# A change to a kernel

A Trainium2 kernel in raw Bass. Each change is traced through the code before it is run; then its result is given, and at the end why.

## The inputs

From the reference program:

~~~python
kernel_name = 'mk_sandwich_d2_jaxref_r8_d1d54d'
~~~

The reference program's inputs, by name, type and shape:

~~~text
L0_attn_x: float32 [2, 512, 512]
L0_attn_w_qkv: float32 [1536, 512]
L0_attn_w_o: float32 [512, 1024]
L0_attn_qc1_w: float32 [1024, 64, 3]
L0_attn_qc1_b: float32 [1024]
L0_attn_qc2_w: float32 [1024, 1024, 3]
L0_attn_qc2_b: float32 [1024]
L0_attn_kc1_w: float32 [256, 64, 3]
L0_attn_kc1_b: float32 [256]
L0_attn_kc2_w: float32 [256, 256, 3]
L0_attn_kc2_b: float32 [256]
L0_attn_key_temp: float32 [1]
L0_ffn_gate_w: int32 [1376, 512]
L0_ffn_gate_s: float32 [1376, 1]
L0_ffn_up_w: int32 [1376, 512]
L0_ffn_up_s: float32 [1376, 1]
L0_ffn_down_w: int32 [512, 1376]
L0_ffn_down_s: float32 [512, 1]
L1_attn_in_proj_w: float32 [18560, 512]
L1_attn_conv_w: float32 [10240, 1, 4]
L1_attn_conv_b: float32 [10240]
L1_attn_dt_bias: float32 [128]
L1_attn_A_log: float32 [128]
L1_attn_D: float32 [128]
L1_attn_norm_w: float32 [8192]
L1_attn_out_proj_w: float32 [512, 8192]
L1_ffn_up: float32 [16, 32, 128]
L1_ffn_down: float32 [16, 128, 32]
L1_ffn_perm: int32 [512]
~~~

## The kernel

This version passes the check below. Parts that the changes do not touch are left out, as marked.

~~~python
from contextlib import ExitStack
import concourse.bass as bass
from concourse import mybir
ALU = mybir.AluOpType
ACT = mybir.ActivationFunctionType
AX = mybir.AxisListType
F32 = mybir.dt.float32
F32R = mybir.dt.float32r
BF16 = mybir.dt.bfloat16
I32 = mybir.dt.int32
P = 128
B, S, D = 2, 512, 512
NT = B * S // P
ZB = S // P
KD = D // P
BANK = 512
LN_EPS = 1e-5
H0, KV0, HD = 16, 4, 64
LAT, KVD = H0 * HD, KV0 * HD
QT, KVT = LAT // P, KVD // P
TAPS = 3
PADT = TAPS - 1
HF = BANK // HD
# ... lines 24 to 41 left out
        self.ps = ctx.enter_context(nc.psum_tensor("ps", [P, 8, BANK], F32))
        self.x = keep("x", [P, NT, D])
        self.ident = keep("ident", [P, P])
        self.half = keep("half", [P, P])
# ... lines 46 to 50 left out
    def sem(self, name):
        self.sems.append(self.nc.alloc_semaphore(name))
        return self.sems[-1]
# ... lines 54 to 67 left out
    for n, (a_hi, a_lo, b_hi, b_lo) in enumerate(terms):
        pe.matmul(out, a_hi, b_hi, start=(n == 0), stop=False)
        pe.matmul(out, a_hi, b_lo, start=False, stop=False)
        last = pe.matmul(out, a_lo, b_hi, start=False, stop=(n == len(terms) - 1))
    return last
def norm_vector(dve, core, s, normed, x_loaded=None, low=None):
# ... lines 74 to 100 left out
def norm_tensor(pe, core, s, normed, low_done=None):
# ... lines 102 to 109 left out
def norm_scalar(act, core, s, xt_of):
    for t in range(NT):
        act.wait_ge(s.turned, t + 1)
        act.activation(xt_of(t), core.ps[:, t % 2, :].rearrange("p (k n) -> p k n", k=KD), ACT.Copy).then_inc(s.xt, 1)
# ... lines 114 to 121 left out
def add_vector(dve, core, s, t, src, scaled):
    dve.bn_stats(core.stats[:, t, :], src).then_inc(s.stats, 1)
# ... lines 124 to 126 left out
    dve.tensor_scalar(core.vare[:, t:t + 1], core.mv[:, t, 1:2], LN_EPS, None, ALU.add).then_inc(s.vare, 1)
# ... lines 128 to 130 left out
    dve.tensor_scalar(scaled[:, t % 2, :], src, core.mv[:, t, 0:1], core.rstd[:, t:t + 1],
                      ALU.subtract, ALU.mult).then_inc(s.scaled, 1)
def add_pool(pool, core, s, t, scaled, at=None):
    at = t if at is None else at
    pool.wait_ge(s.vare, t + 1)
    pool.tensor_tensor(core.rstd[:, t:t + 1], core.vare[:, t:t + 1], core.half[:, 0:1], ALU.pow).then_inc(s.rstd, 1)
    pool.wait_ge(s.scaled, t + 1)
    pool.tensor_tensor(core.x[:, at, :], core.x[:, at, :], scaled[:, t % 2, :], ALU.add).then_inc(s.added, 1)
# ... lines 139 to 146 stand in the diff
        q_tok = keep("q_tok", [P, NT, H0, HD])
        k_tok = keep("k_tok", [P, NT, KV0, HD])
        v_tok = keep("v_tok", [P, NT, KVD])
        neg = keep("neg", [P, P])
# ... lines 151 to 160 stand in the diff
            q_flat = q_tok[:, :, :, :].rearrange("p t h d -> p (t h d)")
            xt = q_flat[:, 0:XTN].rearrange("p (k b n) -> p k b n", k=KD, b=B)
            w1 = q_flat[:, XTN:XTN + NA * TAPS * P].rearrange("p (m t o) -> p m t o", m=NA, t=TAPS)
# ... lines 164 to 166 left out
            wqkv = eb("wqkv", [P, KD, LAT + 2 * KVD])
            b1 = eb("b1", [P, NA])
            pre = eb("pre", [P, 2, B, PADT + S])
            normed = k_tok[:, 0:4, :, :].rearrange("p (i t) h d -> p i (t h d)", i=2)
# ... lines 171 to 177 stand in the diff
            wo_loaded = core.sem("a_wo_loaded")
            ln = NormSems(core, "a")
            pads_zero = core.sem("a_pads_zero")
# ... lines 181 to 185 left out
            c1_done = core.sem("a_c1_done")
            v_ready = core.sem("a_v_ready")
            v_done = core.sem("a_v_done")
            with nc.Block() as blk:
                @blk.sync
                def _(sp):
                    sp.dma_start(core.ident[:, :], c_ident).then_inc(ident_loaded, 16)
                    for i in range(NT // 2):
                        sp.dma_start(x[:, 2 * i:2 * i + 2, :],
                                     x_in[2 * i * P:(2 * i + 2) * P, :].rearrange("(t p) d -> p t d", p=P)).then_inc(x_loaded[i], 16)
                    sp.dma_start(wqkv[:, :, :], w_qkv.rearrange("(k p) o -> p k o", p=P)).then_inc(wqkv_loaded, 16)
                    sp.dma_start(b1[:, :], b_c1).then_inc(b1_loaded, 16)
# ... lines 198 to 204 stand in the diff
                @blk.gpsimd
                def _(pool):
# ... lines 207 to 213 stand in the diff
                @blk.vector
                def _(dve):
                    norm_vector(dve, core, ln, normed, x_loaded)
                    for m in range(NA):
                        which, first = (0, m == 0) if m < QT else (1, m == QT)
                        dve.wait_ge(pre_done, 2 * (m + 1))
                        acc = head_sum[:, which, :, :]
                        src = pre[:, m % 2, :, PADT:]
                        if first:
                            dve.tensor_copy(acc, src).then_inc(summed, 1)
                        else:
                            dve.wait_ge(summed, m)
                            dve.tensor_tensor(acc, acc, src, ALU.add).then_inc(summed, 1)
                    for t in range(NT):
                        dve.wait_ge(v_ready, t + 1)
                        dve.tensor_copy(v_tok[:, t, :], ps[:, 6 + t % 2, 0:KVD]).then_inc(v_done, 1)
                @blk.scalar
                def _(act):
# ... lines 232 to 242 stand in the diff
                            if m >= 2 and b == 0:
                                act.wait_ge(c1_ready, 2 * (m - 1))
                                act.wait_ge(summed, m - 1)
                            act.activation(pre[:, m % 2, b, PADT:], ps[:, (2 * m + b) % 4, :], ACT.Copy).then_inc(pre_done, 1)
# ... lines 247 to 250 left out
                def _(pe):
# ... lines 252 to 255 left out
                    pe.wait_ge(pads_zero, 4)
                    def conv1(m):
                        for b in range(B):
                            pe.wait_ge(pre_done, 2 * m + b + 1)
                            if m >= 1:
                                pe.wait_ge(c1_done, 2 * (m - 1) + b + 1)
# ... lines 262 to 277 left out
                    for t in range(NT):
                        b, z = divmod(t, ZB)
                        if t >= 2:
                            pe.wait_ge(v_done, t - 1)
                        for back in range(2):
                            for k in range(KD):
                                last = pe.matmul(ps[:, 6 + t % 2, back * P:(back + 1) * P],
                                                 xt[:, k, b, 1 - back + z * P:1 - back + (z + 1) * P],
                                                 wqkv[:, k, LAT + KVD + back * P:LAT + KVD + (back + 1) * P],
                                                 start=(k == 0), stop=(k == KD - 1))
# ... lines 288 to 310 stand in the diff
            ssc_done = core.sem("a_ssc_done")
            rn_done = core.sem("a_rn_done")
            rnt_done = core.sem("a_rnt_done")
# ... lines 314 to 425 stand in the diff
            GQ = H0 // KV0
            wo = sb("wo", [P, QT, D])
            k_twice = sb("k_twice", [P, NT, KV0, 2, HD])
            qt = sb("qt", [P, QT, B * S])
            kt = sb("kt", [P, KV0, B * S])
# ... lines 431 to 446 left out
            pt_ready = core.sem("a_pt_ready")
            pt_done = core.sem("a_pt_done")
# ... lines 449 to 454 stand in the diff
            NU = len(units)
            tiles_before = [0]
            for b, z, kv in units:
                tiles_before.append(tiles_before[-1] + z + 1)
            order = [b * ZB + z for b, z, kv in units if kv == 0]
            PV_BANK, OUT_BANK = 6, 7
            NW = QT // KV0
            LAG = 3
            with nc.Block() as blk:
# ... lines 464 to 469 stand in the diff
                        for j in range(TURNS):
                            n = t * TURNS + j
                            if n == TURNS - 1:
# ... lines 473 to 475 left out
                            for i in range(4):
                                if j < TURNS - 1:
                                    src = q_tok[:, t, 8 * j + 2 * i:8 * j + 2 * i + 2, :].rearrange("p h d -> p (h d)")
                                else:
                                    src = k_twice[:, t, i, :, :].rearrange("p e d -> p (e d)")
                                last = pe.transpose(ps[:, n % 4, i * P:(i + 1) * P], src, core.ident[:, :])
                            last.then_inc(turn_ready, 1)
                    pe.wait_ge(turn_done, NT * TURNS)
                    def scores(u):
                        b, z, kv = units[u]
                        wide = (z + 1) * P
                        for i in range(GQ):
                            h = kv * GQ + i
                            at = slice((h % 2) * HD, (h % 2 + 1) * HD)
                            if u >= 1:
                                pe.wait_ge(exp_done, (u - 1) * GQ + i + 1)
                            pe.matmul(ps[:, i, 0:wide], qt[at, h // 2, b * S + z * P:b * S + (z + 1) * P],
                                      kt[at, kv, b * S:b * S + wide], start=True, stop=True).then_inc(sc_ready, 1)
                    def turn(u):
# ... lines 495 to 515 left out
                    def project(n):
                        j, part = divmod(n, KV0)
                        t = order[j]
                        if part == 0:
                            pe.wait_ge(ot_done, 2 * KV0 * (j + 1))
# ... lines 521 to 529 left out
                    for u in range(NU + KV0 + LAG):
# ... lines 531 to 534 left out
                        if u >= KV0 + LAG:
                            project(u - KV0 - LAG)
                        if 1 <= u < NU + 1:
                            turn(u - 1)
                @blk.scalar
                def _(act):
# ... lines 541 to 547 stand in the diff
                        if u < NU:
                            b, z, kv = units[u]
                            wide = (z + 1) * P
                            for i in range(GQ):
# ... lines 552 to 556 left out
                                act.activation(prob[:, u % 2, i, 0:wide], ps[:, i, 0:wide], ACT.Exp,
                                               bias=nmax[:, u % 2, i:i + 1],
                                               accum_out=psum_row[:, u % 2, i:i + 1]).then_inc(exp_done, 1)
                        if u >= 1:
                            for k in range(units[u - 1][1] + 1):
# ... lines 562 to 565 left out
                                act.activation(prob_t[:, (u - 1) % 2, k, :, :],
                                               ps[:, 4 + n % 2, :].rearrange("p (i n) -> p i n", i=GQ), ACT.Copy).then_inc(pt_done, 1)
                @blk.vector
                def _(dve):
                    def top(u, i):
                        b, z, kv = units[u]
                        n = u * GQ + i
                        own = ps[:, i, z * P:(z + 1) * P]
# ... lines 574 to 594 left out
                    def add(j):
# ... lines 596 to 598 left out
                    for e in range(2):
                        dve.tensor_copy(k_twice[:, :, :, e, :], k_tok[:, :, :, :]).then_inc(twice_done, 1)
# ... lines 601 to 613 left out
                def _(pool):
                    for u in range(NU + KV0 + LAG):
                        if u < NU:
                            b, z, kv = units[u]
                            for i in range(GQ):
                                pool.wait_ge(rsum_done, u * GQ + i + 1)
                                p = prob[:, u % 2, i, 0:(z + 1) * P]
                                pool.tensor_tensor(p, p, rsum[:, u % 2, i:i + 1].to_broadcast([P, (z + 1) * P]),
# ... lines 622 to 627 stand in the diff
    with ExitStack() as inner:
        def sb(name, shape, dt=F32):
            return inner.enter_context(nc.sbuf_tensor(name, shape, dt))
        RING = 3
# ... lines 632 to 637 left out
        w_lo = sb("f_w_lo", [P, RING, 2, KD, P], F32R)
        wd_lo = sb("f_wd_lo", [P, FT, D], F32R)
        w_hi = sb("f_w_hi", [P, RING, 2, KD, P], F32R)
# ... lines 641 to 651 left out
        wd_loaded, scales_loaded, w_high, w_low, wd_high, wd_low = (core.sem("f_" + n) for n in (
# ... lines 653 to 658 left out
        with nc.Block() as blk:
            @blk.sync
            def _(sp):
# ... lines 662 to 674 left out
            def _(dve):
# ... lines 676 to 711 left out
            def _(pool):
                norm_pool(pool, core, ln)
                for t in range(NT):
                    add_pool(pool, core, ad, t, scaled)
            @blk.scalar
            def _(act):
# ... lines 718 to 742 left out
            def _(pe):
                norm_tensor(pe, core, ln, normed, xt_lo_done)
                pe.wait_ge(xt_lo_done, NT)
                for n in range(FT * B):
# ... lines 747 to 752 left out
                    cols = slice(b * S, (b + 1) * S)
# ... lines 754 to 766 left out
def state_space(core, w_conv_in, w_gate_in, w_dt, w_out1, chan_wb, dt_bias, a_log, norm_w, c_keep):
    nc, ps, x = core.nc, core.ps, core.x
# ... lines 769 to 773 left out
    with ExitStack() as outer:
# ... lines 775 to 781 left out
        with ExitStack() as inner:
            def sb(name, shape, dt=F32):
                return inner.enter_context(nc.sbuf_tensor(name, shape, dt))
# ... lines 785 to 825 left out
            with nc.Block() as blk:
# ... lines 827 to 844 left out
                def _(pool):
                    pool.memset(ones[:, :], 1.0).then_inc(ones_set, 1)
                    norm_pool(pool, core, ln)
# ... lines 848 to 895 left out
                def _(dve):
# ... lines 897 to 912 left out
                    TERMS = 6
# ... lines 914 to 955 left out
        with ExitStack() as inner:
            def sb(name, shape, dt=F32):
                return inner.enter_context(nc.sbuf_tensor(name, shape, dt))
            RING, MIXES, GATES, YS = 4, 6, 5, 3
# ... lines 960 to 1157 left out
                def turn(bb, i):
                    wait(pe, "feat_done", g, bb, i + 3)
                    if i == 0:
                        wait(pe, "cb_done", g, bb, 1)
                    else:
                        wait(pe, "state_done", g, bb, 2 * i)
                    for z in range(ZB):
                        last = pe.transpose(ps[:, SPARE_C, cols(z)], feat[:, i % RING, cols(z)], core.ident[:, :])
                    last.then_inc(s["hst_ready"], 1)
# ... lines 1167 to 1443 left out
                def square(bb, i):
                    wait(pool, "y_done", g, bb, i + 1)
                    if i == 0:
                        wait(pool, "sum_ready", g, bb, 0)
                    to = sq_sum[:, :] if i == 0 else sq[:, i % 2, :]
                    pool.tensor_tensor(to, y[:, y_at(g, bb, i), :], y[:, y_at(g, bb, i), :], ALU.mult).then_inc(s["sq_done"], 1)
                    if i >= 1:
                        wait(pool, "sq_done", g, bb, i + 1)
                        wait(pool, "sq_added", g, bb, i - 1)
                        pool.tensor_tensor(sq_sum[:, :], sq_sum[:, :], sq[:, i % 2, :], ALU.add).then_inc(s["sq_added"], 1)
# ... lines 1454 to 1487 left out
                def _(sp):
                    sp.dma_start(keep_ls[:, :], c_keep).then_inc(s["const_loaded"], 16)
                    groups(sp, loads)
                @blk.tensor
                def _(pe):
                    pe.wait_ge(s["ones_set"], 1)
                    groups(pe, on_tensor)
                @blk.scalar
                def _(act):
                    groups(act, on_scalar)
                @blk.vector
                def _(dve):
                    dve.wait_ge(s["const_loaded"], 16)
                    groups(dve, on_vector)
                @blk.gpsimd
                def _(pool):
                    pool.memset(ones[:, :], 1.0).then_inc(s["ones_set"], 1)
                    pool.memset(acc[:, :, :], 0.0).then_inc(s["acc_zero"], 1)
                    groups(pool, on_pool)
# ... lines 1507 to 1513 left out
                def _(sp):
                    sp.dma_start(x_old[:, :, :], x_saved).then_inc(x_back, 16)
# ... lines 1516 to 1533 left out
                def _(pool):
                    pool.wait_ge(ad.vare, 1)
                    pool.tensor_tensor(core.rstd[:, :], core.vare[:, :], core.half[:, 0:NT], ALU.pow).then_inc(ad.rstd, 1)
                    pool.wait_ge(x_back, 16)
                    for t in range(1, NT, 2):
                        pool.wait_ge(ad.scaled, t + 1)
                        pool.tensor_tensor(x[:, t, :], x_old[:, t, :], scaled[:, t, :], ALU.add).then_inc(ad.added, 1)
def head_mlp(core, w_up2, w_down2, perm, c_iota, out):
    nc, ps, x = core.nc, core.ps, core.x
# ... lines 1543 to 1545 left out
        def sb(name, shape, dt=F32):
            return inner.enter_context(nc.sbuf_tensor(name, shape, dt))
# ... lines 1548 to 1633 left out
                def measure(t):
                    dve.wait_ge(y_ready, t + 1)
                    dve.bn_stats(core.stats[:, t, :], ps[:, y_bank(t), :]).then_inc(ad.stats, 1)
                    dve.wait_ge(ad.stats, t + 1)
                    dve.bn_aggr(core.mv[:, t, :], core.stats[:, t, :]).then_inc(ad.aggr, 1)
                    dve.wait_ge(ad.aggr, t + 1)
                    dve.tensor_scalar(core.vare[:, t:t + 1], core.mv[:, t, 1:2], LN_EPS, None, ALU.add).then_inc(ad.vare, 1)
                def scale(t):
                    dve.wait_ge(ad.rstd, t + 1)
                    if t >= 2 and t - 2 not in LATE_OWN:
                        dve.wait_ge(ad.added, t - 2 - own_before(t - 2) + 1)
                    if t >= 2 and t - 2 in LATE_OWN:
                        dve.wait_ge(sum_own, own_before(t - 2) + 1)
                    dve.tensor_scalar(scaled[:, t % 2, :], ps[:, y_bank(t), :], core.mv[:, t, 0:1], core.rstd[:, t:t + 1],
                                      ALU.subtract, ALU.mult).then_inc(ad.scaled, 1)
                    if t in LATE_OWN:
                        dve.wait_ge(ad.scaled, t + 1)
                        dve.tensor_tensor(x[:, t, :], x[:, t, :], scaled[:, t % 2, :], ALU.add).then_inc(sum_own, 1)
# ... lines 1652 to 1678 left out
            def _(pool):
                norm_pool(pool, core, ln)
                for t in range(NT + 1):
                    if t < NT:
                        pool.wait_ge(ad.vare, t + 1)
                        pool.tensor_tensor(core.rstd[:, t:t + 1], core.vare[:, t:t + 1], core.half[:, 0:1],
                                           ALU.pow).then_inc(ad.rstd, 1)
                    if t >= 1 and t - 1 not in LATE_OWN:
                        pool.wait_ge(ad.scaled, t)
                        pool.tensor_tensor(x[:, t - 1, :], x[:, t - 1, :], scaled[:, (t - 1) % 2, :], ALU.add).then_inc(ad.added, 1)
# ... lines 1689 to 1715 left out
                def turn(t):
                    pe.wait_ge(ln.normed, t + 1)
                    if t >= 2:
                        pe.wait_ge(xt_lo_done, t - 1 if t <= HALF else t)
                    for k in range(KD):
                        last = pe.transpose(ps[:, turn_bank(t), k * P:(k + 1) * P], normed[:, t % 2, k * P:(k + 1) * P],
                                            core.ident[:, :])
                    last.then_inc(ln.turned, 1)
# ... lines 1724 to 1796 left out
    for name, src, tiles in (("w_c1q", "L0_attn_qc1_w", QT), ("w_c1k", "L0_attn_kc1_w", KVT)):
# ... lines 1798 to 1854 left out
        core = Core(nc, ctx)
# ... lines 1856 to 1877 left out
~~~

## The check

Each version is built for the chip and then run in the instruction-level simulator with its race detector on. The run must end, and the outputs must be finite and agree with the reference within bounds. A version can fail by a data race, a semaphore race, a deadlock, NaN or inf, wrong values, a read of memory that it has not written, or a refusal by the build. The simulator fills memory that was never written with NaN and refuses most reads of bytes that still belong to an earlier tile.

## Change 1, to the kernel above

~~~diff
--- before.py
+++ after.py
@@ -139,8 +139,9 @@
 def attention(core, x_in, w_qkv, w_o, w_c1q, w_c1k, b_c1, w_c2q, w_c2k, b_c2q, b_c2k, key_temp,
               c_ident, c_neg, c_sel, c_cos, c_sin):
     nc, ps, x = core.nc, core.ps, core.x
-    QCHUNKS = QT
     NA = QT + KVT
+    RAWS, WS, PAIRS, JT = 2, 3, S // 2, NT // 2
+    NI = 4 * QT
     with ExitStack() as outer:
         def keep(name, shape, dt=F32):
             return outer.enter_context(nc.sbuf_tensor(name, shape, dt))
@@ -151,10 +152,10 @@
         with ExitStack() as inner:
             def sb(name, shape, dt=F32):
                 return inner.enter_context(nc.sbuf_tensor(name, shape, dt))
-            q1 = sb("q1", [P, QT, B, PADT + S])
+            q1 = sb("q1", [P, QT, B, 2, 1 + S // 2])
             k1 = sb("k1", [P, KVT, B, PADT + S])
             head_sum = sb("head_sum", [P, 2, B, S])
-            w2 = sb("w2", [P, QCHUNKS, TAPS, BANK])
+            w2 = sb("w2", [P, RAWS, TAPS, BANK])
             w2k = sb("w2k", [P, KVT, TAPS, KVD])
             sel = sb("sel", [P, BANK + KVD])
             XTN = KD * B * (1 + S)
@@ -171,7 +172,7 @@
             x_loaded = [core.sem(f"a_x_loaded{i}") for i in range(NT // 2)]
             wqkv_loaded = core.sem("a_wqkv_loaded")
             w1_loaded = core.sem("a_w1_loaded")
-            w2_loaded = [core.sem(f"a_w2_loaded{c}") for c in range(QCHUNKS)]
+            w2_loaded = [core.sem(f"a_w2_loaded{i}") for i in range(RAWS)]
             small_loaded = core.sem("a_small_loaded")
             ident_loaded = core.sem("a_ident_loaded")
             b1_loaded = core.sem("a_b1_loaded")
@@ -198,7 +199,7 @@
                     sp.dma_start(w1[:, 0:QT, :, :], w_c1q.rearrange("m p t o -> p m t o")).then_inc(w1_loaded, 16)
                     sp.dma_start(w1[:, QT:NA, :, :], w_c1k.rearrange("m p t o -> p m t o")).then_inc(w1_loaded, 16)
                     sp.dma_start(sel[:, :], c_sel).then_inc(small_loaded, 16)
-                    for c in range(QCHUNKS):
+                    for c in range(RAWS):
                         sp.dma_start(w2[:, c, :, :], w_c2q[0, :, c * TAPS:(c + 1) * TAPS, :]).then_inc(w2_loaded[c], 16)
                     sp.dma_start(w2k[:, :, :, :], w_c2k.rearrange("k p t o -> p k t o")).then_inc(small_loaded, 16)
                     sp.dma_start(neg[:, :], c_neg).then_inc(small_loaded, 16)
@@ -207,7 +208,7 @@
                     pool.memset(core.half[:, :], -0.5).then_inc(half_set, 1)
                     pool.memset(xt[:, :, :, 0:1], 0.0).then_inc(pads_zero, 1)
                     pool.memset(pre[:, :, :, 0:PADT], 0.0).then_inc(pads_zero, 1)
-                    pool.memset(q1[:, :, :, 0:PADT], 0.0).then_inc(pads_zero, 1)
+                    pool.memset(q1[:, :, :, :, 0:1], 0.0).then_inc(pads_zero, 1)
                     pool.memset(k1[:, :, :, 0:PADT], 0.0).then_inc(pads_zero, 1)
                     pool.wait_ge(half_set, 1)
                     norm_pool(pool, core, ln)
@@ -232,11 +233,14 @@
                     norm_scalar(act, core, ln, lambda t: xt[:, :, t // ZB, 1 + (t % ZB) * P:1 + (t % ZB + 1) * P])
                     act.wait_ge(b1_loaded, 16)
                     def store_conv1(m):
-                        dst = q1[:, m] if m < QT else k1[:, m - QT]
                         for b in range(B):
                             act.wait_ge(c1_ready, 2 * m + b + 1)
-                            act.activation(dst[:, b, PADT:], ps[:, 4 + b, :], ACT.Identity,
-                                           bias=b1[:, m:m + 1]).then_inc(c1_done, 1)
+                            if m < QT:
+                                act.activation(q1[:, m, b, :, 1:], ps[:, 4 + b, :].rearrange("p (j e) -> p e j", e=2),
+                                               ACT.Identity, bias=b1[:, m:m + 1]).then_inc(c1_done, 1)
+                            else:
+                                act.activation(k1[:, m - QT, b, PADT:], ps[:, 4 + b, :], ACT.Identity,
+                                               bias=b1[:, m:m + 1]).then_inc(c1_done, 1)
                     for m in range(NA):
                         for b in range(B):
                             act.wait_ge(pre_ready, 2 * m + b + 1)
@@ -288,23 +292,33 @@
                         last.then_inc(v_ready, 1)
                     conv1(NA - 1)
             early.close()
-            cos = sb("cos", [P, ZB, HD // 2])
-            sin = sb("sin", [P, ZB, HD // 2])
+            cos = sb("cos", [P, 2, ZB, HD // 2])
+            sin = sb("sin", [P, 2, ZB, HD // 2])
             bq = sb("bq", [P, LAT])
             bk = sb("bk", [P, KVD])
             temp = sb("temp", [P, 1])
-            raw = sb("raw", [P, 2, HF, HD])
-            sq = sb("sq", [P, 2, HF, HD])
+            t_hi = sb("t_hi", [P, WS, 2, B, PAIRS], F32R)
+            t_lo = sb("t_lo", [P, WS, 2, B, PAIRS], F32R)
+            w_hi = sb("w_hi", [P, WS, 2, BANK], F32R)
+            w_lo = sb("w_lo", [P, WS, 2, BANK], F32R)
+            raw = sb("raw", [P, 2, KV0, HD])
+            sq = sb("sq", [P, HF, HD])
             unit = sb("unit", [P, 2, HF, HD])
-            rot = sb("rot", [P, 2, 4, HF, HD // 2])
-            ss = sb("ss", [P, 2, HF])
-            ssc = sb("ssc", [P, 2, HF])
-            rn = sb("rn", [P, 2, HF])
-            rnt = sb("rnt", [P, 2, HF])
+            rot = sb("rot", [P, 4, HF, HD // 2])
+            ss = sb("ss", [P, HF])
+            ssc = sb("ssc", [P, HF])
+            rn = sb("rn", [P, HF])
+            rnt = sb("rnt", [P, HF])
+            x_flat = x[:, :, :].rearrange("p t d -> p (t d)")
+            ends = x_flat[:, 0:2 * BANK].rearrange("p (i n) -> p i n", i=2)
+            mixed = x_flat[:, 2 * BANK:6 * BANK].rearrange("p (i k n) -> p i k n", i=2, k=2)
+            t_raw = x_flat[:, 6 * BANK:8 * BANK].rearrange("p (k b n) -> p k b n", k=2, b=B)
             rope_loaded = core.sem("a_rope_loaded")
-            w2b_loaded = [core.sem(f"a_w2b_loaded{c}") for c in range(QCHUNKS)]
+            bias_twice = core.sem("a_bias_twice")
+            ends_done, mixed_done, w_high, w_low, t_one, t_two, t_high, t_low, item_done, pass_ready, early_done, part_done, final_done = (
+                core.sem("a_" + name) for name in ("ends_done", "mixed_done", "w_high", "w_low", "t_one", "t_two", "t_high", "t_low",
+                                                   "item_done", "pass_ready", "early_done", "part_done", "final_done"))
             c2_ready = core.sem("a_c2_ready")
-            chunk_read = core.sem("a_chunk_read")
             raw_done = core.sem("a_raw_done")
             sq_done = core.sem("a_sq_done")
             ss_done = core.sem("a_ss_done")
@@ -314,112 +328,287 @@
             unit_done = core.sem("a_unit_done")
             rot_done = core.sem("a_rot_done")
             rope_done = core.sem("a_rope_done")
-            units = [("k", 0, t) for t in range(NT)] + [("q", n, t) for n in range(2) for t in range(NT)]
+            NK = NT
+            units = [("k", 0, t, 0) for t in range(NT)] + [("q", n, j, e) for n in range(2) for j in range(JT) for e in range(2)]
+            INNER = 2 * QT
+            def inner_item(r):
+                return r < INNER
+            def tile_of(j, e):
+                return j // 2 * ZB + j % 2 * 2 + e
+            def part(n, j, e):
+                return q_tok[:, tile_of(j, e), n * HF:(n + 1) * HF, :].rearrange("p h d -> p (h d)")
+            def pass_of(r):
+                return r // QT, r // QT % 2, r % QT
+            def wait_pass(eng, p, j):
+                if p < 2 and j == JT - 1:
+                    eng.wait_ge(item_done, (p + 1) * QT)
+                else:
+                    eng.wait_ge(pass_ready, (JT - 1) * min(p, 2) + JT * max(p - 2, 0) + j + 1)
+            START = 2
+            ROPE_AT = 3 * QT + 2
+            TAIL = WS
+            def schedule(prepare, rope_k, evict, rope_q):
+                for r in range(START):
+                    prepare(r)
+                rope_k()
+                for r in range(START, ROPE_AT + 2 * JT):
+                    if r < NI:
+                        prepare(r)
+                    if r % QT == 1 and QT < r < NI:
+                        for j in range(JT):
+                            evict(r // QT - 1, j)
+                    if r >= ROPE_AT:
+                        rope_q(r - ROPE_AT)
+                for j in range(JT):
+                    evict(3, j)
+                    for e in range(2):
+                        rope_q(2 * JT + 2 * j + e)
+                rope_q(4 * JT)
             with nc.Block() as blk:
                 @blk.sync
                 def _(sp):
-                    sp.dma_start(cos[:, :, :], c_cos.rearrange("(z p) j -> p z j", p=P)).then_inc(rope_loaded, 16)
-                    sp.dma_start(sin[:, :, :], c_sin.rearrange("(z p) j -> p z j", p=P)).then_inc(rope_loaded, 16)
+                    with nc.allow_non_contiguous_dma(reason="rope tables, once"):
+                        for table, src in ((cos, c_cos), (sin, c_sin)):
+                            sp.dma_start(table[:, 0, :, :], src.rearrange("(z p) j -> p z j", p=P)).then_inc(rope_loaded, 16)
+                            sp.dma_start(table[:, 1, :, :].rearrange("p (z e) j -> p z (e j)", e=2),
+                                         src.rearrange("(z p e) j -> p z (e j)", p=P, e=2)).then_inc(rope_loaded, 16)
                     sp.dma_start(bk[:, :], b_c2k.partition_broadcast(P)).then_inc(rope_loaded, 16)
                     sp.dma_start(bq[:, :], b_c2q.partition_broadcast(P)).then_inc(rope_loaded, 16)
                     sp.dma_start(temp[:, :], key_temp.partition_broadcast(P)).then_inc(rope_loaded, 16)
-                    for c in range(QCHUNKS):
-                        sp.wait_ge(chunk_read, c + 1)
-                        sp.dma_start(w2[:, c, :, :], w_c2q[1, :, c * TAPS:(c + 1) * TAPS, :]).then_inc(w2b_loaded[c], 16)
+                    for r in range(RAWS, NI):
+                        p, n, c = pass_of(r)
+                        if inner_item(r - RAWS):
+                            sp.wait_ge(mixed_done, 2 * (r - RAWS + 1))
+                        else:
+                            sp.wait_ge(w_low, r - RAWS + 1)
+                        taps = w_c2q[n, :, c * TAPS:(c + 1) * TAPS, :]
+                        if inner_item(r):
+                            sp.dma_start(w2[:, r % RAWS, :, :], taps).then_inc(w2_loaded[r % RAWS], 16)
+                        else:
+                            sp.dma_start(w2[:, r % RAWS, 0:TAPS:2, :], taps[:, 0:TAPS:2, :]).then_inc(w2_loaded[r % RAWS], 16)
                 @blk.tensor
                 def _(pe):
                     pe.wait_ge(small_loaded, 48)
-                    for u, (kind, n, t) in enumerate(units):
-                        b, z = divmod(t, ZB)
+                    for u in range(NK):
+                        b, z = divmod(u, ZB)
                         if u >= 4:
                             pe.wait_ge(raw_done, u - 3)
-                        bank = u % 4
-                        src, tiles, wide = (k1, KVT, KVD) if kind == "k" else (q1, QT, BANK)
-                        dst = ps[:, bank, 0:wide]
-                        for c in range(tiles):
-                            if kind == "q" and t == 0:
-                                pe.wait_ge((w2_loaded, w2b_loaded)[n][c], 16)
+                        dst = ps[:, u % 4, 0:KVD]
+                        for c in range(KVT):
                             for tap in range(TAPS):
-                                w = w2k[:, c, tap, :] if kind == "k" else w2[:, c, tap, :]
-                                mm = pe.matmul(dst, src[:, c, b, z * P + tap:(z + 1) * P + tap], w,
-                                               start=(c == 0 and tap == 0), stop=False)
-                            if kind == "q" and n == 0 and t == NT - 1:
-                                mm.then_inc(chunk_read, 1)
-                        other = head_sum[:, 1 if kind == "q" else 0, b, z * P:(z + 1) * P]
-                        pe.matmul(dst, other, sel[:, BANK:] if kind == "k" else sel[:, 0:BANK],
+                                pe.matmul(dst, k1[:, c, b, z * P + tap:(z + 1) * P + tap], w2k[:, c, tap, :],
+                                          start=(c == 0 and tap == 0), stop=False)
+                        pe.matmul(dst, head_sum[:, 0, b, z * P:(z + 1) * P], sel[:, BANK:],
                                   start=False, stop=True).then_inc(c2_ready, 1)
+                    def item(r, tiles):
+                        p, n, c = pass_of(r)
+                        closing = not inner_item(r)
+                        pe.wait_ge(w_low, r + 1)
+                        pe.wait_ge(t_low, r + 1)
+                        for j in tiles:
+                            b, half = divmod(j, 2)
+                            cols = slice(half * P, (half + 1) * P)
+                            if c == 0 and p == 0 and j == 0:
+                                pe.wait_ge(raw_done, NK)
+                            if c == 0 and 1 <= p <= 2:
+                                pe.wait_ge(part_done, 2 * (JT * (p - 1) + j + 1))
+                            if c == 0 and p == 3:
+                                pe.wait_ge(final_done, 2 * (j + 1))
+                            for kind in range(2):
+                                dst = ps[:, 2 * j + kind, :]
+                                a_hi, a_lo = t_hi[:, r % WS, kind, b, cols], t_lo[:, r % WS, kind, b, cols]
+                                pe.matmul(dst, a_hi, w_hi[:, r % WS, kind, :], start=(c == 0), stop=False)
+                                pe.matmul(dst, a_hi, w_lo[:, r % WS, kind, :], start=False, stop=False)
+                                last = pe.matmul(dst, a_lo, w_hi[:, r % WS, kind, :], start=False,
+                                                 stop=(c == QT - 1 and not closing))
+                            if j == JT - 1:
+                                last.then_inc(item_done, 1)
+                            elif c == QT - 1 and not closing:
+                                last.then_inc(pass_ready, 1)
+                            if c == QT - 1 and closing:
+                                for e in range(2):
+                                    tokens = head_sum[:, 1, b, half * 2 * P + e:(half + 1) * 2 * P:2]
+                                    last = pe.matmul(ps[:, 2 * j + e, :], tokens, sel[:, 0:BANK], start=False, stop=True)
+                                last.then_inc(pass_ready, 1)
+                    for r in range(NI - TAIL):
+                        item(r, range(JT))
+                    for j in range(JT):
+                        for r in range(NI - TAIL, NI):
+                            item(r, [j])
                 @blk.vector
                 def _(dve):
-                    dve.wait_ge(rope_loaded, 80)
+                    def prepare(r):
+                        p, n, c = pass_of(r)
+                        even, odd = q1[:, c, :, 0, :], q1[:, c, :, 1, :]
+                        if r >= 1:
+                            dve.wait_ge(t_low, r)
+                        if inner_item(r):
+                            dve.tensor_tensor(t_raw[:, 0, :, :], odd[:, :, 0:PAIRS], even[:, :, 1:], ALU.add).then_inc(t_one, 1)
+                            dve.wait_ge(ends_done, r + 1)
+                            if r >= 2:
+                                dve.wait_ge(w_low, r - 1)
+                            for kind, op in ((0, ALU.add), (1, ALU.subtract)):
+                                dve.tensor_tensor(mixed[:, r % 2, kind, :], ends[:, r % 2, :], w2[:, r % RAWS, 1, :],
+                                                  op).then_inc(mixed_done, 1)
+                            src = mixed[:, r % 2, :, :]
+                        else:
+                            dve.tensor_tensor(t_raw[:, 0, :, :], even[:, :, 0:PAIRS], even[:, :, 1:], ALU.subtract).then_inc(t_one, 1)
+                            src = w2[:, r % RAWS, 0:TAPS:2, :]
+                        dve.wait_ge(w_high, r + 1)
+                        dve.tensor_tensor(w_lo[:, r % WS, :, :], src, w_hi[:, r % WS, :, :].bitcast(F32),
+                                          ALU.subtract).then_inc(w_low, 1)
+                    def evict(p, j):
+                        n = p % 2
+                        wait_pass(dve, p, j)
+                        if p < 2:
+                            both = unit[:, j % 2, :, :].rearrange("p h d -> p (h d)")
+                            dve.tensor_tensor(both, ps[:, 2 * j, :], bq[:, n * BANK:(n + 1) * BANK], ALU.add).then_inc(early_done, 1)
+                            dve.wait_ge(early_done, JT * p + j + 1)
+                            dve.tensor_tensor(part(n, j, 0), both, ps[:, 2 * j + 1, :], ALU.add).then_inc(part_done, 1)
+                            dve.tensor_tensor(part(n, j, 1), both, ps[:, 2 * j + 1, :], ALU.subtract).then_inc(part_done, 1)
+                        else:
+                            for e in range(2):
+                                dve.scalar_tensor_tensor(out=part(n, j, e), in0=part(n, j, e), scalar=0.5, in1=ps[:, 2 * j + e, :],
+                                                         op0=ALU.mult, op1=ALU.add).then_inc(final_done, 1)
                     def first(u):
-                        kind, n, t = units[u]
-                        heads = KV0 if kind == "k" else HF
-                        bias = bk[:, :] if kind == "k" else bq[:, n * BANK:(n + 1) * BANK]
-                        r = raw[:, u % 2, 0:heads, :]
                         dve.wait_ge(c2_ready, u + 1)
                         if u >= 2:
                             dve.wait_ge(sq_done, u - 1)
-                        dve.tensor_tensor(r.rearrange("p h d -> p (h d)"), ps[:, u % 4, 0:heads * HD], bias,
+                        dve.tensor_tensor(raw[:, u % 2, :, :].rearrange("p h d -> p (h d)"), ps[:, u % 4, 0:KVD], bk[:, :],
                                           ALU.add).then_inc(raw_done, 1)
-                    def second(u):
-                        kind, n, t = units[u]
+                    def measure(u):
+                        kind, n, t, e = units[u]
                         heads = KV0 if kind == "k" else HF
                         dve.wait_ge(sq_done, u + 1)
-                        dve.tensor_reduce(ss[:, u % 2, 0:heads], sq[:, u % 2, 0:heads, :], AX.X, ALU.add).then_inc(ss_done, 1)
+                        if u >= 1:
+                            dve.wait_ge(ssc_done, u)
+                        dve.tensor_reduce(ss[:, 0:heads], sq[:, 0:heads, :], AX.X, ALU.add).then_inc(ss_done, 1)
                         dve.wait_ge(ss_done, u + 1)
-                        dve.tensor_scalar(ssc[:, u % 2, 0:heads], ss[:, u % 2, 0:heads], 1e-24,
-                                          1.0 if kind == "k" else float(HD), ALU.max, ALU.mult).then_inc(ssc_done, 1)
+                        if u >= 1:
+                            dve.wait_ge(rn_done, u)
+                        dve.tensor_scalar(ssc[:, 0:heads], ss[:, 0:heads], 1e-24, 1.0 if kind == "k" else float(HD),
+                                          ALU.max, ALU.mult).then_inc(ssc_done, 1)
+                    def scale(u):
+                        kind, n, t, e = units[u]
+                        heads = KV0 if kind == "k" else HF
                         dve.wait_ge(rn_done, u + 1)
-                        dve.tensor_scalar(rnt[:, u % 2, 0:heads], rn[:, u % 2, 0:heads],
-                                          temp[:, 0:1] if kind == "k" else 1.0, None, ALU.mult).then_inc(rnt_done, 1)
-                        dve.wait_ge(rnt_done, u + 1)
+                        if kind == "k":
+                            dve.tensor_scalar(rnt[:, 0:heads], rn[:, 0:heads], temp[:, 0:1], None, ALU.mult).then_inc(rnt_done, 1)
+                            dve.wait_ge(rnt_done, u + 1)
+                            src, by = raw[:, u % 2, :, :], rnt
+                        else:
+                            src, by = q_tok[:, tile_of(t, e), n * HF:(n + 1) * HF, :], rn
                         if u >= 2:
                             dve.wait_ge(rot_done, 4 * (u - 1))
-                        dve.tensor_tensor(unit[:, u % 2, 0:heads, :], raw[:, u % 2, 0:heads, :],
-                                          rnt[:, u % 2, 0:heads].unsqueeze(2).to_broadcast([P, heads, HD]),
+                        dve.tensor_tensor(unit[:, u % 2, 0:heads, :], src, by[:, 0:heads].unsqueeze(2).to_broadcast([P, heads, HD]),
                                           ALU.mult).then_inc(unit_done, 1)
-                    def third(u):
-                        kind, n, t = units[u]
+                    def turn(u):
+                        kind, n, t, e = units[u]
                         heads = KV0 if kind == "k" else HF
-                        r = rot[:, u % 2, :, 0:heads, :]
+                        dst = k_tok[:, t, :, :] if kind == "k" else q_tok[:, tile_of(t, e), n * HF:(n + 1) * HF, :]
                         dve.wait_ge(rot_done, 4 * (u + 1))
-                        for part, op in ((0, ALU.subtract), (1, ALU.add)):
-                            at = slice(part * HD // 2, (part + 1) * HD // 2)
-                            if kind == "k":
-                                dve.tensor_tensor(k_tok[:, t, :, at], r[:, 2 * part], r[:, 2 * part + 1],
-                                                  op).then_inc(rope_done, 1)
-                            else:
-                                dve.tensor_tensor(q_tok[:, t, n * HF:(n + 1) * HF, at], r[:, 2 * part],
-                                                  r[:, 2 * part + 1], op).then_inc(rope_done, 1)
-                    for u in range(len(units) + 1):
-                        if u < len(units):
-                            first(u)
+                        dve.wait_ge(unit_done, u + 1)
+                        for half, op in ((0, ALU.subtract), (1, ALU.add)):
+                            dve.tensor_tensor(dst[:, :, half * HD // 2:(half + 1) * HD // 2], rot[:, 2 * half, 0:heads, :],
+                                              rot[:, 2 * half + 1, 0:heads, :], op).then_inc(rope_done, 1)
+                    def rope_k():
+                        dve.wait_ge(rope_loaded, 16 * 7)
+                        for u in range(NK + 1):
+                            if u < NK:
+                                first(u)
+                                measure(u)
+                            if u >= 1:
+                                turn(u - 1)
+                            if u < NK:
+                                scale(u)
+                        dve.wait_ge(bias_twice, 1)
+                    def rope_q(v):
+                        u = NK + v
+                        if v < 4 * JT:
+                            measure(u)
+                        if v >= 1:
+                            turn(u - 1)
+                        if v < 4 * JT:
+                            scale(u)
+                    schedule(prepare, rope_k, evict, rope_q)
+                @blk.scalar
+                def _(act):
+                    def prepare(r):
+                        p, n, c = pass_of(r)
+                        if r >= WS:
+                            act.wait_ge(item_done, r - WS + 1)
+                        act.wait_ge(t_one, r + 1)
+                        act.wait_ge(t_two, r + 1)
+                        act.activation(t_hi[:, r % WS, :, :, :], t_raw[:, :, :, :], ACT.Copy).then_inc(t_high, 1)
+                        if inner_item(r):
+                            act.wait_ge(mixed_done, 2 * (r + 1))
+                            act.activation(w_hi[:, r % WS, :, :], mixed[:, r % 2, :, :], ACT.Copy).then_inc(w_high, 1)
+                        else:
+                            act.wait_ge(w2_loaded[r % RAWS], 16 * (r // RAWS + 1))
+                            act.activation(w_hi[:, r % WS, :, :], w2[:, r % RAWS, 0:TAPS:2, :], ACT.Copy).then_inc(w_high, 1)
+                    def square(u):
+                        kind, n, t, e = units[u]
+                        if kind == "k":
+                            heads, src = KV0, raw[:, u % 2, :, :]
+                            act.wait_ge(raw_done, u + 1)
+                        else:
+                            heads, src = HF, q_tok[:, tile_of(t, e), n * HF:(n + 1) * HF, :]
+                            act.wait_ge(final_done, u - NK + 1)
                         if u >= 1:
-                            third(u - 1)
-                        if u < len(units):
-                            second(u)
+                            act.wait_ge(ss_done, u)
+                        act.activation(sq[:, 0:heads, :], src, ACT.Square).then_inc(sq_done, 1)
+                    def rope_k():
+                        for u in range(NK):
+                            square(u)
+                        act.wait_ge(rope_loaded, 16 * 7)
+                        act.activation(bq[:, :], bq[:, :], ACT.Copy, scale=2.0).then_inc(bias_twice, 1)
+                    def rope_q(v):
+                        if v < 4 * JT:
+                            square(NK + v)
+                    schedule(prepare, rope_k, lambda p, j: None, rope_q)
                 @blk.gpsimd
                 def _(pool):
-                    pool.wait_ge(rope_loaded, 80)
-                    for u, (kind, n, t) in enumerate(units):
+                    def prepare(r):
+                        p, n, c = pass_of(r)
+                        even, odd = q1[:, c, :, 0, :], q1[:, c, :, 1, :]
+                        if inner_item(r):
+                            pool.wait_ge(w2_loaded[r % RAWS], 16 * (r // RAWS + 1))
+                            if r >= 2:
+                                pool.wait_ge(mixed_done, 2 * (r - 1))
+                            pool.tensor_tensor(ends[:, r % 2, :], w2[:, r % RAWS, 0, :], w2[:, r % RAWS, 2, :], ALU.add).then_inc(ends_done, 1)
+                        if r >= 1:
+                            pool.wait_ge(t_low, r)
+                        if inner_item(r):
+                            pool.tensor_tensor(t_raw[:, 1, :, :], even[:, :, 1:], odd[:, :, 0:PAIRS], ALU.subtract).then_inc(t_two, 1)
+                        else:
+                            pool.tensor_tensor(t_raw[:, 1, :, :], odd[:, :, 1:], odd[:, :, 0:PAIRS], ALU.subtract).then_inc(t_two, 1)
+                        pool.wait_ge(t_high, r + 1)
+                        pool.tensor_tensor(t_lo[:, r % WS, :, :, :], t_raw[:, :, :, :], t_hi[:, r % WS, :, :, :].bitcast(F32),
+                                           ALU.subtract).then_inc(t_low, 1)
+                    def rope(u):
+                        kind, n, t, e = units[u]
                         heads = KV0 if kind == "k" else HF
-                        r = raw[:, u % 2, 0:heads, :]
-                        pool.wait_ge(raw_done, u + 1)
-                        if u >= 2:
-                            pool.wait_ge(ss_done, u - 1)
-                        pool.tensor_tensor(sq[:, u % 2, 0:heads, :], r, r, ALU.mult).then_inc(sq_done, 1)
                         pool.wait_ge(ssc_done, u + 1)
-                        pool.tensor_tensor(rn[:, u % 2, 0:heads], ssc[:, u % 2, 0:heads], core.half[:, 0:heads],
-                                           ALU.pow).then_inc(rn_done, 1)
+                        if u >= 1:
+                            pool.wait_ge(unit_done, u)
+                        pool.tensor_tensor(rn[:, 0:heads], ssc[:, 0:heads], core.half[:, 0:heads], ALU.pow).then_inc(rn_done, 1)
                         pool.wait_ge(unit_done, u + 1)
-                        if u >= 2:
-                            pool.wait_ge(rope_done, 2 * (u - 1))
+                        if u >= 1:
+                            pool.wait_ge(rope_done, 2 * u)
                         pair = unit[:, u % 2, 0:heads, :].rearrange("p h (j e) -> p h j e", e=2)
-                        z = t % ZB
-                        for i, (e, table) in enumerate(((0, cos), (1, sin), (0, sin), (1, cos))):
-                            pool.tensor_tensor(rot[:, u % 2, i, 0:heads, :], pair[:, :, :, e],
-                                               table[:, z:z + 1, :].to_broadcast([P, heads, HD // 2]),
+                        which, z = (0, t % ZB) if kind == "k" else (1, t % 2 * 2 + e)
+                        for i, (side, table) in enumerate(((0, cos), (1, sin), (0, sin), (1, cos))):
+                            pool.tensor_tensor(rot[:, i, 0:heads, :], pair[:, :, :, side],
+                                               table[:, which, z:z + 1, :].to_broadcast([P, heads, HD // 2]),
                                                ALU.mult).then_inc(rot_done, 1)
+                    def rope_k():
+                        pool.wait_ge(rope_loaded, 16 * 7)
+                        for u in range(NK):
+                            rope(u)
+                    def rope_q(v):
+                        if v < 4 * JT:
+                            rope(NK + v)
+                    schedule(prepare, rope_k, lambda p, j: None, rope_q)
         with ExitStack() as inner:
             def sb(name, shape, dt=F32):
                 return inner.enter_context(nc.sbuf_tensor(name, shape, dt))
@@ -449,6 +638,7 @@
             pv_ready = core.sem("a_pv_ready")
             ot_done = core.sem("a_ot_done")
             wo_ready = core.sem("a_wo_ready")
+            x_back = core.sem("a_x_back")
             ad = AddSems(core, "a_add")
             TURNS = (QT + KV0) // 4
             units = [(b, z, kv) for b in range(B) for z in reversed(range(ZB)) for kv in range(KV0)]
@@ -464,6 +654,7 @@
                 @blk.sync
                 def _(sp):
                     sp.dma_start(wo[:, :, :], w_o.rearrange("(k p) o -> p k o", p=P)).then_inc(wo_loaded, 16)
+                    sp.dma_start(x[:, :, :], x_in.rearrange("(t p) d -> p t d", p=P)).then_inc(x_back, 16)
                 @blk.tensor
                 def _(pe):
                     for t in range(NT):
@@ -541,7 +732,8 @@
                     for t in range(NT):
                         for j in range(TURNS):
                             n = t * TURNS + j
-                            dst = qt[:, 4 * j:4 * j + 4, t * P:(t + 1) * P] if j < TURNS - 1 else kt[:, :, t * P:(t + 1) * P]
+                            at = t // 2 * 2 * P + t % 2
+                            dst = qt[:, 4 * j:4 * j + 4, at:at + 2 * P - 1:2] if j < TURNS - 1 else kt[:, :, t * P:(t + 1) * P]
                             act.wait_ge(turn_ready, n + 1)
                             act.activation(dst, ps[:, n % 4, :].rearrange("p (i n) -> p i n", i=4), ACT.Copy).then_inc(turn_done, 1)
                     for u in range(NU + 1):
@@ -622,6 +814,8 @@
                                                    ALU.mult).then_inc(prob_done, 1)
                         if u >= KV0 + LAG and (u - KV0 - LAG) % KV0 == KV0 - 1:
                             j = (u - KV0 - LAG) // KV0
+                            if j == 0:
+                                pool.wait_ge(x_back, 16)
                             add_pool(pool, core, ad, j, scaled, order[j])
 def feed_forward(core, w_gate, w_up, w_down, s_gate, s_up, s_down):
     nc, ps, x = core.nc, core.ps, core.x
~~~

### Trace

1. Hunks in order.
 - Constants: RAWS=2, WS=3, PAIRS=256, JT=4, NI=32; QCHUNKS goes.
 - `q1` becomes [P,8,2,2,257], split by token parity; `w2` shrinks to 2 slots; `w2_loaded` has 2 semaphores.
 - Block 1: two w2 DMAs, a new q1 pad memset, a deinterleaving `store_conv1`.
 - Block 2: new F32R `t_hi/t_lo/w_hi/w_lo`, single-buffered `sq/rot/ss/ssc/rn/rnt`, scratch `ends/mixed/t_raw` over `x`, 13 named semaphores and `bias_twice`, and a new schedule on PE, DVE, ACT, Pool and SP.
 - Block 3: `x` reloaded under `x_back`, a strided `qt` write, and a Pool wait.

2. Algebra. With index 1+j in each parity, E=x[2j], Em=x[2j-2], Om=x[2j-1], O=x[2j+1].
 - The inner passes give A=(Om+E)(w0+w2+w1) and B=(E-Om)(w0+w2-w1). A+B=2(E(w0+w2)+Om·w1) and A-B=2(Om(w0+w2)+E·w1).
 - The outer passes add (Em-E)w0 in bank 2j and (O-Om)w2 in bank 2j+1.
 - The sums are Em·w0+Om·w1+E·w2 and Om·w0+E·w1+O·w2, which is the three-tap convolution.
 - Bias: `bq` is doubled by ACT, then `scalar=0.5` halves it back. The head sum is added once, in closing passes, through tokens `half*2*P + e` step 2 (128 of them). Values agree.

3. Space in phase 2, in bytes per partition.
 - x 16384, ident and half 1024, q_tok 32768, k_tok 8192, v_tok 8192, neg 512: 67072.
 - q1 32896, k1 8224, head_sum 8192, w2 12288, w2k 6144, sel 3072: 137888.
 - cos and sin 2048, bq 4096, bk 1024, temp 4: 145060.
 - Four F32R buffers at 12288 each: 194212. raw 2048, sq 2048, unit 4096, rot 4096, smalls 128: 206628.
 - Printed uses imply about 320 more for stats, mv, vare and rstd. The Trainium skill's SBUF page gives about 208 KiB usable, 212992, so nearly 6 KB remain. Some Core lines are left out. Phase 1 holds wqkv (24576) and pre (8224) instead and is smaller.

4. Scratch over `x`: ends 0..1023, mixed 1024..3071, t_raw 3072..4095 elements, exactly 4096. `x` was last used by the norm in block 1. Block 3 reloads all of it, and `pool.wait_ge(x_back, 16)` stands before the first `add_pool`. The printed `add_vector` reads `src`, not x.

5. w2 loads. Slots 0 and 1 are filled in block 1. For r=2 SP waits `mixed_done` 2; DVE's mixed waited `ends_done`, so the Pool read is over too. For r=17 the wait is `mixed_done` 32, the total of 16 items. For r=18 it is `w_low` 17, and that DVE read follows `w_high`, so ACT has read it. Consumers wait 16*(r//2+1); at r=31 that is 256 after 16 loads. Is more than one load in flight per semaphore? No, each load waits for its slot's previous consumer. Outer loads skip tap 1, which outer items never read.

6. Prepare ring.
 - r=0: DVE t_one and Pool t_two let ACT write t_hi; Pool then writes t_lo. ends → mixed → w_high → w_lo. No cycle.
 - t_raw is rewritten after `t_low` r; Pool's t_lo waited `t_high`, so ACT's read is covered.
 - mixed slot r%2 waits `w_low` r-1; ends slot waits `mixed_done` 2(r-1).
 - r=3: ACT waits `item_done` 1; DVE and Pool write w_lo and t_lo only after w_high and t_high, inheriting that wait. PE's item waited w_low and t_low, so their reads of the hi buffers are over as well.
 - r=31 needs `item_done` 29, item 28, the last item before the tail order. The tail therefore starts with all inputs obtainable.

7. PSUM passes. K units use banks 0..3; item 0 waits `raw_done` 8 before bank 0. Pass 1, j waits `part_done` 2(j+1); pass 2 waits 2(4+j+1); pass 3 waits `final_done` 2(j+1).
 - pass_ready: 3 after pass 0, 6 after pass 1, 10 after pass 2, 14 at the end. wait_pass asks j+1, 4+j, 7+j, 11+j; for p<2, j=3 asks item_done 8 or 16. All match.
 - In the closing pass the inc sits on the head-sum matmul of bank 2j+1, and the TensorE page says matmuls complete in program order.
 - The tail makes r=29,30,31 (c=5,6,7) per j, so bank groups finish in j order.

8. Deadlock at pass edges. r=9: prepare(9) needs `item_done` 7, items 0..6, before evict(0) frees item 8. r=25: prepare(25) needs 23, items up to 22; evict(2) then frees item 24. prepare(27) needs 25, item 24, after that eviction in DVE order. The engines agree.

9. Evictions. `both` lives in `unit[:, j % 2]`, free since `turn(7)` waited rot_done 32. Its RAW is closed by `early_done`. Could j=2 overwrite it under the reads of j=0? The wait on early_done of j=1, issued behind those reads on the FIFO Vector queue, stands between. evict(2) re-reads q_tok; PE waited part_done before producing pass_ready. Each DVE instruction has one PSUM tensor.

10. Rope chain.
 - sq waits `ss_done` u; ss waits `ssc_done` u; ssc waits `rn_done` u; rn waits `unit_done` u; rot waits `rope_done` 2u; unit waits `rot_done` 4(u-1).
 - DVE runs measure(u), turn(u-1), scale(u). Pool's rope(u) needs unit_done u+1 and rope_done 2u, both issued by then.
 - rnt is rewritten only after turn(u-1) waited unit_done u.
 - raw slot: sq_done u-1 covers ACT, and turn(u-2)'s unit_done covers DVE.
 - q unit v waits final_done v+1: v=0..7 after evict(2), v=8+2j+e after evict(3,j). The last, 16, only turns.

11. Token order. tile_of(j,e)=4b+2·half+e; `at = t // 2 * 2 * P + t % 2` puts it back at natural positions, t=7: 769 to 1023 step 2, 128 columns. Rope table row z*2+e holds token 256z+2p+e, read as `t % 2 * 2 + e`. Rope DMAs count 7, wait 112.

12. Legality. The pad memset is [P,8,2,2,1] at a uniform step of 257, so it folds. `store_conv1` reads [P,2,256] and writes the same shape. pads_zero still totals 4. F32R operands come from ACT, DVE and Pool writes with F32R output; `feed_forward` declares similar buffers, though its producing lines are left out. Groups mix F32R and F32 matmuls in one bank; the Trainium skill does not say this is refused, and PSUM accumulates fp32. The semaphore count is unchanged: 15 removed, 15 added.

13. Weighing. No fault follows from the printed lines. The riskiest new access is PE's read of the three-slot `t`/`w` rings, closed by `pe.wait_ge(w_low, r + 1)`, `pe.wait_ge(t_low, r + 1)` and `act.wait_ge(item_done, r - WS + 1)`. Space and mixed-dtype accumulation are the remaining doubts. The forecast is a pass.

Verdict before the run: it passes the check (chance of passing: 83 in 100).

### Result

The version passed the check. It also gave the right result on a Trainium2 chip.

## Why change 1 passed

A near version deadlocked:

~~~text
DeadlockException: Deadlock detected!
simulate(): machine quiescent with 13 timeline(s) still parked — deadlock:
  Core 0: DVE is stuck at I-2200 (TensorScalarPtr, kernel.py:461): a_pass_ready (Sem139) is 14 and must be >= 15. Everything found on this core that adds to it has run; PE I-1612 (Matmult, kernel.py:425) is the last in program order.
  Core 0: PL is stuck at I-2874 (EventSemaphore, just before kernel.py:584): a_ssc_done (Sem147) is 23 and must be >= 24. DVE I-2216 (TensorScalarPtr, kernel.py:479) would add 1, but comes 11 instructions after I-2200, where DVE is stuck.
  Core 0: PE is stuck at I-2890 (EventSemaphore, just
~~~

From that version to this one (the hunks that bear on the fault; 6 others are left out):

~~~diff
--- before.py
+++ after.py
@@ -346,17 +346,23 @@
                     eng.wait_ge(pass_ready, (JT - 1) * min(p, 2) + JT * max(p - 2, 0) + j + 1)
             START = 2
-            ROPE_AT = {0: 3 * QT + 2, 1: 4 * QT + 2}
+            ROPE_AT = 3 * QT + 2
+            TAIL = WS
             def schedule(prepare, rope_k, evict, rope_q):
                 for r in range(START):
                     prepare(r)
                 rope_k()
-                for r in range(START, 5 * QT + 3):
+                for r in range(START, ROPE_AT + 2 * JT):
                     if r < NI:
                         prepare(r)
-                    if r % QT == 1 and r > QT:
-                        evict(r // QT - 1)
-                    for n, at in ROPE_AT.items():
-                        if at <= r <= at + QT:
-                            rope_q(n * 2 * JT + r - at, r - at < QT)
+                    if r % QT == 1 and QT < r < NI:
+                        for j in range(JT):
+                            evict(r // QT - 1, j)
+                    if r >= ROPE_AT:
+                        rope_q(r - ROPE_AT)
+                for j in range(JT):
+                    evict(3, j)
+                    for e in range(2):
+                        rope_q(2 * JT + 2 * j + e)
+                rope_q(4 * JT)
             with nc.Block() as blk:
                 @blk.sync
~~~

The easiest place to break is the new schedule's link between loop index and pass number. Only passes 0 to 3 exist, and PE increments `pass_ready` 3+3+4+4 = 14 times. In this version `if r % QT == 1 and QT < r < NI:` fires at r = 9, 17 and 25, giving passes 0, 1 and 2. Pass 3 is evicted once, afterwards, by `evict(3, j)`, whose last wait is `2*3 + 4 + 3 + 1` = 14.

The near version looped over `range(START, 5 * QT + 3)`, that is to r = 42, with only `r > QT` as guard. It also fired at r = 33 and r = 41, and 41 // 8 - 1 = 4. `evict(4)` with j = 0 waits for 6 + 8 + 0 + 1 = 15. The message shows exactly this: `a_pass_ready` is 14 and must be >= 15, with every adder run. Pool's wait for `a_ssc_done` 24 follows. It belongs to unit 23 (v = 15), whose `measure` comes after that eviction at r = 41.

The deciding rule is from the code: a wait must not exceed the increments that exist. The present loop still reaches r = 33, so `r < NI` also keeps pass 3 from being evicted twice, which would halve the stored sums again and add the banks a second time (not run).

The trace in hindsight. The forecast was right. Step 7 carries most of it: 14 increments of `pass_ready`, and waits j+1, 4+j, 7+j and 11+j, so at most 14. That holds only if `evict` is never called with pass 4, and no step tests this. Step 8 runs r = 9 and r = 25 but not r = 33, and the guard `QT < r < NI` is never quoted. Step 12 rested on left-out producer lines of `feed_forward` for the F32R operands, and step 3 on left-out `Core` lines. The pass settles both doubts for the build, as well as F32R and F32 matmuls in one accumulation group; the separate chip run gave the right result too.

To carry over. When a software-pipelined loop is extended past its last work item to drain later stages, list every index at which a modulo condition fires and compare the largest wait that results with the total increments its semaphore receives.
